# Gated cross-attention layer followed by one selected feed-forward weight

A Trainium2 kernel in raw Bass, and a series of changes to it. Each change is traced through the code, then its result is given.

The kernel folds the attention weights once, then moves `NT` row tiles of `x` through a software pipeline in which `steps` gives every engine the same sequence of steps. The tensor engine forms scores, attention sums and, for each pair of tiles, seven feed-forward products in the PSUM places `chain`, `side_sum` and `cross`; the last two tiles go through `lone`. The scalar and vector engines make the high and low fp16 halves of each pair's operands in stages such as `x2s`, the sync queue transposes them into `x2T`, and the vector engine adds each finished product into `xr`. All order between engines comes from counted semaphores such as `f_done`, `f_added`, `x2_hi`, `x2_lo` and `x2T_turned`, whose targets are the pair's number times a fixed count per pair, plus a place within the pair.

## The inputs

The reference program's inputs, by name, type and shape:

~~~text
x: float32 [4, 2048, 512]
ctx_768: float32 [4, 77, 384]
g_xattn: float32 [1]
g_ffn: float32 [1]
L0_xattn_Wq: float32 [512, 1024]
L0_xattn_Wk: float32 [384, 1024]
L0_xattn_Wv: float32 [384, 1024]
L0_xattn_Wo: float32 [1024, 512]
L0_xattn_bo: float32 [512]
L0_ffn_W: float32 [8, 512, 512]
L0_ffn_b: float32 [8, 512]
L0_ffn_logits: float32 [8]
L0_ffn_u: float32 [8]
~~~

## The kernel

This version passes the check below. Parts that the changes do not touch are left out, as marked.

~~~python
from contextlib import ExitStack
import concourse.bass as bass
from concourse import mybir
ALU = mybir.AluOpType
ACT = mybir.ActivationFunctionType
AX = mybir.AxisListType
F32 = mybir.dt.float32
F16 = mybir.dt.float16
U32 = mybir.dt.uint32
P = 128
HEADS = 16
DH = 64
EPS = 1e-5
FOLD_BITS = 7
XN_BITS = 8
PROB_BITS = 14
WF_BITS = 12
FLOOR = 1e-15
def flamingo_layer(nc, x, ctx_in, g_xattn, g_ffn, wq, wk, wv, wo, bo, ffn_w, ffn_b, logits, u, out):
    B, SQ, D = x.shape
    _, J, CD = ctx_in.shape
    ID = HEADS * DH
    HJ = HEADS * J
    NOPS = ffn_w.shape[0]
    KT = D // P
    CT = CD // P
    HP = ID // P
    BJ = B * J
    NQ = SQ // P
    NC = -(-HJ // P)
    PW = 2 * J
    CORE = DH
    REST = J - CORE
    MAIN = HEADS * CORE // P
    BODY = (NC - 1) * P
    TAIL = HJ - BODY
    TH = TAIL // 2
    LOW = NC * P
    KEYS = 2 * NC * P
    SIDE = 4 * P
    FOURS = HP // 2
    assert BODY == (MAIN + 1) * P and TAIL % 2 == 0 and TAIL + TH <= P
    HB = 512 // J
    BANKS = [(h, min(h + HB, HEADS)) for h in range(0, HEADS, HB)]
    NT = B * NQ
    RING = 2 * B
    FIRST = 6
    LOOPS = (NT - 2 - FIRST) // RING
    HD = D // 2
    PAIRS = NT // 2 - 1
    PRODUCTS = 7
    assert B == 4 and D == 512 and len(BANKS) == 3 and (NT - 2 - FIRST) % RING == 0
    with ExitStack() as stack:
        def sb(name, shape, dt=F32):
            return stack.enter_context(nc.sbuf_tensor(name, shape, dt))
        def sem(name):
            return stack.enter_context(nc.semaphore(name))
        class Carve:
            def __init__(self, base):
                self.base, self.at = base, 0
            def take(self, words):
                self.at += words
                return self.base[:, self.at - words:self.at]
        A_WORDS = B * HJ
# ... lines 65 to 80 left out
        MAIN_WORDS = B * 2 * MAIN * D // 2
# ... lines 82 to 87 left out
        def at(start, words):
            return work[:, start:start + words]
# ... lines 90 to 114 left out
        c = Carve(fold_area)
        c.at = A_WORDS
        lone_stage = [c.take(D).bitcast(F16).rearrange("p (s n) -> p s n", s=2) for _ in range(2)]
        lone_turned = [c.take(D).bitcast(F16).rearrange("p (s j k n) -> p s j k n", s=2, j=2, k=2) for _ in range(2)]
        corner_raw = c.take(D).rearrange("p (k n) -> p k n", k=2)
        corner_split = c.take(D).bitcast(F16).rearrange("p (s k n) -> p s k n", s=2, k=2)
        wf_raw = at(x2T_at, KT * D).rearrange("p (k n) -> p k n", k=KT)
        wf_quarter = [[wf_raw[:, 2 * r:2 * r + 2, n * HD:(n + 1) * HD] for n in range(2)] for r in range(2)]
        wf_sum = [room.rearrange("p (k n) -> p k n", k=2) for room in (xr[:, RING - 2, :], xr[:, RING - 1, :], room_b)]
        c = Carve(work)
        c.at = folds
        kT = c.take(HP * BJ).rearrange("p (h n) -> p h n", h=HP)
        wqT = c.take(HP * D).rearrange("p (h n) -> p h n", h=HP)
# ... lines 128 to 139 left out
        VV, WO, KK, WQ, WF = range(5)
        FROM = [0, 6, 11, 16, 19]
        PARTS = [5, 4, 4, 2, 1]
        amax, top, pow2, rcp = red[:, 24:29], red[:, 29:34], red[:, 34:39], red[:, 39:44]
        scale_v, scale_q, scale_f, back_o = red[:, 44:45], red[:, 45:46], red[:, 46:47], red[:, 47:48]
        def part_of(m, n):
            return red[:, FROM[m] + n:FROM[m] + n + 1]
        def parts_of(m):
            return red[:, FROM[m]:FROM[m] + PARTS[m] + 1]
# ... lines 149 to 157 left out
        banks = stack.enter_context(nc.psum_tensor("banks", [P, 8, 512], F32))
        S_BANKS = 4
# ... lines 160 to 194 left out
        s_done, mx_ready, nmx_ready, exp_done = sem("s_done"), sem("mx_ready"), sem("nmx_ready"), sem("exp_done")
        rsum_ready, p_ready, p_hi, p_lo, pT_turned, pad_zeroed = (
            sem("rsum_ready"), sem("p_ready"), sem("p_hi"), sem("p_lo"), sem("pT_turned"), sem("pad_zeroed"))
        p_tail, pT_parts = sem("p_tail"), [sem(f"pT_part{i}") for i in range(3)]
        o_done, x2_ready, x2_stats, x2_var, ve2_ready, x2_rstd, x2n_ready, x2b_ready = (
            sem("o_done"), sem("x2_ready"), sem("x2_stats"), sem("x2_var"), sem("ve2_ready"), sem("x2_rstd"), sem("x2n_ready"), sem("x2b_ready"))
        x2_summed, x2_hi, x2_lo, x2T_turned = sem("x2_summed"), sem("x2_hi"), sem("x2_lo"), sem("x2T_turned")
        f_done, f_added, out_ready = sem("f_done"), sem("f_added"), sem("out_ready")
        x2_lone_hi, x2_lone_lo, f_lone = sem("x2_lone_hi"), sem("x2_lone_lo"), sem("f_lone")
        x2T_high, x2T_low = ([sem(f"{w}{n}") for n in range(2)] for w in ("x2T_high", "x2T_low"))
        corner_loaded, corner_hi, corner_lo = sem("corner_loaded"), sem("corner_hi"), sem("corner_lo")
        block = stack.enter_context(nc.Block())
        def tile(o, m, lag):
            return o + (m + lag) // RING, (m + lag) % RING
        def valid(o):
            return not isinstance(o, int) or 0 <= o < NT // RING
        def nth(o, m, per=1):
            return o * (RING * per) + m * per
        def nth_pair(o, m, per=1):
            return o * (RING // 2 * per) + m // 2 * per
        def number(o, m):
            return o * RING + m if isinstance(o, int) else None
        def is_tile(o, m, *n):
            return number(o, m) in n
        def positive(o, m, back):
            return not isinstance(o, int) or o * RING + m - back >= 0
        def paired(o, m):
            return not isinstance(o, int) or 0 <= o * RING + m < 2 * PAIRS
        def rows_of(o, m):
            return m % B, bass.ds((o * 2 + m // B) * P, P)
        GROUPS = 4
        def group_place(g):
            start = 2 * g * 2 * HD
            count = 1 if g == 3 else 2
            return x2T[:, start:start + count * 2 * HD].rearrange("p (s j k n) -> p s j k n", s=2, j=count, k=2)
        def group_stage(g):
            return x2s[:, 0:2 * (HD if g == 3 else D)].rearrange("p (s n) -> p s n", s=2)
        def operand(i):
            g, j = ((0, 0), (0, 1), (2, 0), (1, 0), (3, 0), (1, 1), (2, 1))[i]
            return group_place(g)[:, :, j]
        def lone_bank(n, half):
            return banks[:, 2 * (n - 2 * PAIRS) + half, 0:HD]
        AS_LOADED, AS_SUMMED = (0, 1, 6), (4, 3, 2, 5)
        def xn_place(o, m):
            return room_b if is_tile(o, m, 0, 1) else xn_late
        def xT_place(o, m):
            return xT_second if is_tile(o, m, 1) else xT
        PIECES = [(0, 2), (2, 3)]
        EARLY = BANKS[1][1] * CORE // P
        def turned_early(o, m):
            return is_tile(o, m, 0, NT - 1)
        def heads_of(piece):
            return BANKS[piece[0]][0], BANKS[piece[1] - 1][1]
        def probs_place(o, m):
            return pT_last if is_tile(o, m, NT - 1) else pT
        def s_bank(m, k):
            h0, h1 = BANKS[k]
            return banks[:, (3 * m + k) % S_BANKS, 0:(h1 - h0) * J]
        def steps(eng, step):
            for n in range(FIRST):
                step(0, n)
            with eng.Fori(0, LOOPS) as o:
                for n in range(RING):
                    step(*tile(o, FIRST, n))
            for n in range(FIRST + LOOPS * RING, NT + 2):
                step(*tile(0, 0, n))
        UNITS = KT * HP
        VALUES = B * FOURS
        ROUND = [0, 4, 6, 2]
        STAGED_VALUES = [3, 6, 9, 12, 14]
        STAGED_KEYS = [3, 7, 11, 15, 19, 23, 25]
        V_PIECES = [(0, 2), (2, 4), (4, 8)]
        V_GROUPS = [(0, 2), (2, 4), (4, 6), (6, 7), (7, 8)]
        PROJECT, REMAINDER, VALUE, SPREAD, TURN, KEY, PASS = range(7)
        VISITS = [(PROJECT, 0), (PROJECT, 1), (PROJECT, 2), (REMAINDER, 0), (VALUE, 0), (PROJECT, 3), (REMAINDER, 1), (VALUE, 1),
# ... lines 270 to 277 left out
        def place_of(kind, n=0):
            return VISITS.index((kind, n))
        def pair_of(kind, n=0):
            return ROUND[place_of(kind, n) % len(ROUND)]
        def visited_last(place):
            last = place - len(ROUND)
            return visited_last(last) if last >= 0 and VISITS[last][0] == PASS else last
        LAST_FOLDED = (1, 2, 3, 0)
        def key_unit(v):
            return (1 + v % 2, v // 2) if v < 2 * HP else ((v // HP + 1) % KT, v % HP)
        def staged(n):
            return n in STAGED_VALUES
        def staged_before(n):
            return sum(m < n for m in STAGED_VALUES)
        def key_staged(v):
            return v in STAGED_KEYS
        def key_staged_before(v):
            return sum(key_staged(n) for n in range(v))
        def highs_after(n):
            return n + 1 - staged_before(n + 1)
        def key_highs_after(v):
            return v + 1 - key_staged_before(v + 1)
        def pair_banks(first):
            return banks[:, first:first + 2, 0:BJ].rearrange("p e (b j) -> p e b j", b=B)
        def pair_of_stage(stage):
            return stage.rearrange("p e (b j) -> p e b j", b=B)
        def pair_of_heads(k, s, h):
# ... lines 305 to 307 left out
        def value_chunks(n, s):
            return vw[:, n // FOURS, s, 2 * (n % FOURS):2 * (n % FOURS) + 2, :]
# ... lines 310 to 312 left out
        def by_head(ap):
            return ap.rearrange("p (h n) -> p h n", n=J)
        def by_core(ap):
            return ap.rearrange("p (h n) -> p h n", n=CORE)
        def by_rest(ap):
            return ap.rearrange("p (h n) -> p h n", n=REST)
        def low(lo, value, scale, hi):
            return nc.vector.scalar_tensor_tensor(out=lo, in0=value, scalar=scale, in1=hi, op0=ALU.mult, op1=ALU.subtract)
        @block.sync
        def _(sp):
            for b in range(B):
                sp.dma_start(ctx_raw[:, b, :], ctx_in[b, :, :]).then_inc(ctx_loaded[b], 16)
            for n, (h0, h1) in enumerate(V_PIECES):
                cols = slice(h0 * P, h1 * P)
                sp.dma_start(wv_raw[:, :, cols], wv.rearrange("(k p) n -> p k n", p=P)[:, :, cols]).then_inc(wv_loaded[n], 16)
            sp.dma_start(pick[0:1, 0:NOPS], logits.rearrange("(a n) -> a n", a=1)).then_inc(small_loaded, 16)
            sp.dma_start(pick[0:1, 8:8 + NOPS], u.rearrange("(a n) -> a n", a=1)).then_inc(small_loaded, 16)
            sp.dma_start(room_b, bo.rearrange("(a n) -> a n", a=1).to_broadcast([P, D])).then_inc(bo_loaded, 16)
            for n in range(4):
                rows = slice(n * HP // 4, (n + 1) * HP // 4)
                sp.dma_start(wo_raw[:, rows, :], wo.rearrange("(h p) n -> p h n", p=P)[:, rows, :]).then_inc(wo_loaded[n], 16)
            for n in range(2):
                cols = slice(n * ID // 2, (n + 1) * ID // 2)
                sp.dma_start(wk_raw[:, :, cols], wk.rearrange("(k p) n -> p k n", p=P)[:, :, cols]).then_inc(wk_loaded[n], 16)
            sp.wait_ge(idx_ready, 1)
            op = sp.value_load(pick_idx[0:1, 0:1], min_val=0, max_val=NOPS - 1)
# ... lines 339 to 343 left out
            def due(semaphore, count):
                sp.wait_ge(semaphore, count)
                sp.sem_inc(turn_due, 1)
# ... lines 347 to 352 left out
            def load_x(ol, ml):
                if positive(ol, ml, RING):
                    sp.wait_ge(out_stored[ml], nth(ol, 0, 16) // RING if isinstance(ol, int) else ol * 16)
                if is_tile(ol, ml, RING - 1):
                    sp.wait_ge(xT_turned, 32)
                batch, rows = rows_of(ol, ml)
                sp.dma_start(xr[:, ml, :], x[batch, rows, :]).then_inc(x_loaded[ml], 16)
            def turn_group(g):
                sp.dma_start_transpose(group_place(g).rearrange("p s j k n -> p (s j k) n"),
                                       group_stage(g).rearrange("p s n -> p (s n)")).then_inc(x2T_turned, 16)
            sp.wait_ge(pads_set, 1)
            for t in range(KT):
                sp.wait_ge(side_lo, 4 * (t + 1))
                sp.dma_start_transpose(vw_side[:, t].rearrange("p b c n -> p (b c) n"),
                                       sides[:, t].rearrange("p b n -> p (b n)")).then_inc(side_turned, 16)
            sp.wait_ge(bo_ready, 3)
# ... lines 369 to 382 left out
            def step(o, m):
                o1, m1 = tile(o, m, 1)
                if m % 2 == 0:
# ... lines 386 to 398 left out
                    if valid(o1) and not is_tile(o, m, 0):
                        turn_x(o1, m1)
                    if is_tile(o, m, NT):
                        turn_lone(NT - 2)
                    if valid(pair[0]) and paired(*pair):
                        due(x2_lo, nth_pair(*pair, GROUPS) + 4)
                        turn_group(3)
                else:
                    pair = tile(o, m, -3)
                    if valid(pair[0]) and paired(*pair):
                        due(x2_lo, nth_pair(*pair, GROUPS) + 1)
                        if positive(*pair, 2):
                            due(f_done, nth_pair(*pair, PRODUCTS) - PRODUCTS + 2)
# ... lines 412 to 419 left out
                if is_tile(o, m, NT - 1):
                    sp.wait_ge(s_done, len(BANKS) * NT)
                    sp.dma_start(corner_raw, ffn_w[bass.ds(op, 1), 0:HD, HD:D].rearrange("o (k p) n -> p (o k) n", p=P)).then_inc(corner_loaded, 16)
                if valid(o):
                    turned = probs_place(o, m)
# ... lines 425 to 449 left out
            def store_pair(o, m):
                sp.wait_ge(f_added, nth_pair(o, m, PRODUCTS) + PRODUCTS)
                for half in range(2):
                    batch, rows = rows_of(o, m + half)
                    sp.dma_start(out[batch, rows, :], xr[:, m + half, :]).then_inc(out_stored[m + half], 16)
            def turn_lone(n):
                place, stage = lone_turned[n - 2 * PAIRS], lone_stage[n - 2 * PAIRS]
                due(x2_lone_hi, n - 2 * PAIRS + 1)
                sp.dma_start_transpose(place[:, 0].rearrange("p j k n -> p (j k) n"), stage[:, 0, :]).then_inc(x2T_high[n - 2 * PAIRS], 16)
                due(x2_lone_lo, n - 2 * PAIRS + 1)
                sp.dma_start_transpose(place[:, 1].rearrange("p j k n -> p (j k) n"), stage[:, 1, :]).then_inc(x2T_low[n - 2 * PAIRS], 16)
            def store_lone(n):
                o, m = tile(0, 0, n)
                batch, rows = rows_of(o, m)
                if n == NT - 1:
                    for half in range(2):
                        cols = slice(half * HD, (half + 1) * HD)
                        sp.wait_ge(out_ready, 2 * (n - 2 * PAIRS) + half + 1)
                        sp.dma_start(out[batch, rows, cols], xr[:, m, cols]).then_inc(out_stored[m], 16)
                else:
                    sp.wait_ge(out_ready, 2 * (n - 2 * PAIRS) + 2)
                    sp.dma_start(out[batch, rows, :], xr[:, m, :]).then_inc(out_stored[m], 16)
            steps(sp, step)
            for r in range(RING):
                sp.wait_ge(out_stored[r], 16 * (NT // RING) + (16 if r == (NT - 1) % RING else 0))
        @block.gpsimd
        def _(pool):
# ... lines 477 to 496 left out
            def side_split(t):
                value, side = side_stage[t % 2], sides[:, t]
                pool.wait_ge(side_staged, 2 * (t + 1))
                nc.gpsimd.tensor_copy(side[:, :, 0:P + TAIL], value).then_inc(side_hi, 1)
                pool.wait_ge(side_hi, t + 1)
                nc.gpsimd.tensor_tensor(side[:, :, 2 * P:3 * P], value[:, :, 0:P], side[:, :, 0:P], ALU.subtract).then_inc(side_lo, 1)
                for n, at in enumerate((P + TAIL, 3 * P + TAIL)):
                    half = slice(P + n * TH, P + (n + 1) * TH)
                    nc.gpsimd.tensor_tensor(side[:, :, at:at + TH], value[:, :, half], side[:, :, half], ALU.subtract).then_inc(side_lo, 1)
                nc.gpsimd.tensor_copy(side[:, :, 3 * P:3 * P + TAIL], side[:, :, P:P + TAIL]).then_inc(side_lo, 1)
            def value_split(n):
# ... lines 508 to 550 left out
            def step(o, m):
                on, mn = tile(o, m, 2)
                o2, m2 = tile(o, m, -2)
                if valid(o2):
                    pool.wait_ge(x2_var, nth(o2, m2) + 1)
                    nc.gpsimd.tensor_tensor(ve2, mv2[:, 1:2], eps, ALU.add).then_inc(ve2_ready, 1)
                    pool.wait_ge(ve2_ready, nth(o2, m2) + 1)
                    nc.gpsimd.tensor_tensor(rstd2, ve2, neg_half, ALU.pow).then_inc(x2_rstd, 1)
                if valid(o2):
                    pool.wait_ge(x2n_ready, nth(o2, m2) + 1)
                if valid(o2) and m % 2 == 1 and paired(o2, m2):
                    pair = nth_pair(o2, m2, GROUPS)
                    left, right = slice(0, HD), slice(HD, D)
                    if positive(o2, m2, 2):
                        pool.wait_ge(x2_lo, pair)
                    nc.gpsimd.tensor_tensor(room_c, room_b[:, left], room_b[:, right], ALU.add).then_inc(x2_summed, 1)
                    pool.wait_ge(x2_summed, pair + 1)
                    nc.gpsimd.tensor_tensor(room_b[:, left], room_a[:, left], room_b[:, left], ALU.subtract).then_inc(x2_summed, 1)
                    pool.wait_ge(x2_summed, pair + 2)
                    pool.wait_ge(x2_lo, pair + 1)
                    nc.gpsimd.tensor_tensor(room_a[:, left], room_c, room_a[:, left], ALU.subtract).then_inc(x2_summed, 1)
                    pool.wait_ge(x2_summed, pair + 3)
                    nc.gpsimd.tensor_tensor(room_a[:, right], room_a[:, right], room_a[:, left], ALU.subtract).then_inc(x2_summed, 1)
                if valid(o2):
                    if is_tile(o2, m2, 0):
                        pool.wait_ge(bias_ready, 1)
                    if is_tile(o2, m2, NT - 2, NT - 1):
                        pool.wait_ge(x2_lone_lo, number(o2, m2) - 2 * PAIRS + 1)
                    nc.gpsimd.tensor_tensor(xr[:, m2, :], xr[:, m2, :], bias, ALU.add).then_inc(x2b_ready, 1)
                if valid(on):
                    x_scale(on, mn)
                if is_tile(o, m, 0):
                    weights_summed()
            steps(pool, step)
        @block.scalar
        def _(act):
            for b in range(B):
                act.wait_ge(ctxT_done, b + 1)
                nc.scalar.copy(ctxT[:, :, b * J:(b + 1) * J],
                               banks[:, b, 0:CT * J].rearrange("p (k n) -> p k n", k=CT)).then_inc(ctxT_copied, 1)
            act.wait_ge(small_loaded, 32)
            act.wait_ge(pick_step, 2)
            nc.scalar.activation(pick[0:1, 24:32], pick[0:1, 16:24], ACT.Exp, accum_out=pick[0:1, 32:33]).then_inc(pick_step, 1)
# ... lines 594 to 596 left out
            act.wait_ge(pick_step, 5)
            nc.scalar.activation(pick[0:1, 48:56], pick[0:1, 40:48], ACT.Ln, scale=-1.0).then_inc(pick_step, 1)
            act.wait_ge(gates_loaded, 32)
            nc.scalar.activation(gates, gate_in, ACT.Tanh).then_inc(gate_ready, 1)
            def x_normalized(o1, m1):
                act.wait_ge(x_rstd, nth(o1, m1, 2) + 2)
                if not is_tile(o1, m1, 0, 1):
                    act.wait_ge(xT_turned, nth(o1, m1, 16))
                    act.wait_ge(p_lo, nth(o1, m1, 4) - 4)
                nc.scalar.activation(xn_place(o1, m1), xr[:, m1, :], ACT.Identity, bias=nm1, scale=rstd1).then_inc(xn_ready, 1)
            def x_high(o1, m1):
                act.wait_ge(xn_ready, nth(o1, m1) + 1)
                if positive(o1, m1, 1):
                    act.wait_ge(xT_turned, nth(o1, m1, 16))
                nc.scalar.activation(xs[:, 0, :], xn_place(o1, m1), ACT.Copy, scale=2.0 ** XN_BITS).then_inc(x_hi, 1)
            for h0, h1 in V_GROUPS:
                act.wait_ge(v_done, h1)
# ... lines 614 to 620 left out
            act.wait_ge(v_copied, len(V_GROUPS))
            nc.scalar.activation(vT[:, 5:HP, :], vT[:, 5:HP, :], ACT.Copy, scale=scale_v).then_inc(v_scaled_end, 1)
            def side_copied(t):
                act.wait_ge(side_done, 2 * (t + 1))
# ... lines 625 to 628 left out
                for e in range(2):
                    place = side_stage[t % 2].rearrange("p b (i e m) -> p b i e m", i=FOURS, e=2)[:, :, :, e, :]
                    value = banks[:, pair_of(REMAINDER, t) + e, 0:B * HP * REST].rearrange("p (b i m) -> p b i m", b=B, i=FOURS)
                    nc.scalar.copy(place, value).then_inc(side_staged, 1)
            def value_high(n):
                first = pair_of(VALUE, n)
# ... lines 635 to 657 left out
            def copy_q(n):
                first = pair_of(TURN, n)
                act.wait_ge(wqT_done, 2 * n + 2)
                act.wait_ge(scale_q_ready, 1)
                nc.scalar.activation(wqT[:, 2 * n:2 * n + 2, :], banks[:, first:first + 2, :], ACT.Copy, scale=scale_q).then_inc(wqT_copied[n % 2], 1)
            for kind, n in VISITS:
                if kind == PROJECT and n > 0:
# ... lines 665 to 678 left out
            def exponentials(o, m, k):
                h0, h1 = BANKS[k]
                act.wait_ge(nmx_ready, nth(o, m, len(BANKS)) + k + 1)
                o1, m1 = tile(o, m, 1)
                if k == 2 and valid(o1):
                    act.wait_ge(x_lo, nth(o1, m1) + 1)
                for h in range(h0, h1):
                    nc.scalar.activation(probs_of(h, h + 1), s_bank(m, k)[:, (h - h0) * J:(h - h0 + 1) * J], ACT.Exp,
                                         bias=nmx[:, h:h + 1], scale=exp_scale, accum_out=sums[:, h:h + 1]).then_inc(exp_done, 1)
            def probs_high(o, m, n):
                h0, h1 = heads_of(PIECES[n])
                act.wait_ge(p_ready, nth(o, m, 2) + n + 1)
                if not positive(o, m, 1):
                    act.wait_ge(pad_zeroed, 2)
                elif n == 0:
                    act.wait_ge(pT_turned, nth(o, m, 16))
                    if is_tile(o, m, 1):
                        for part_turned in pT_parts:
                            act.wait_ge(part_turned, 16)
                values = by_head(probs_of(h0, h1))
                nc.scalar.activation(by_core(ps[:, h0 * CORE:h1 * CORE]), values[:, :, 0:CORE], ACT.Copy,
                                     scale=2.0 ** PROB_BITS).then_inc(p_hi, 1)
                nc.scalar.activation(by_rest(ps[:, MAIN * P + h0 * REST:MAIN * P + h1 * REST]), values[:, :, CORE:J], ACT.Copy,
                                     scale=2.0 ** PROB_BITS).then_inc(p_hi, 1)
            def group_high(g, value):
                nc.scalar.activation(group_stage(g)[:, 0, :], value, ACT.Copy, scale=2.0 ** XN_BITS).then_inc(x2_hi, 1)
            def group_high_of(o, m, g):
                if positive(o, m, 2) or g > 0:
                    act.wait_ge(x2T_turned, nth_pair(o, m, 16 * GROUPS) + 16 * g)
                if g == 0:
                    act.wait_ge(x2n_ready, nth(o, m) + 1)
                    if is_tile(o, m, 0):
                        act.wait_ge(wf_lo, PRODUCTS)
                    group_high(0, room_a)
                elif g == 1:
                    act.wait_ge(x2n_ready, nth(o, m) + 2)
                    act.wait_ge(x2_summed, nth_pair(o, m, GROUPS) + 2)
                    group_high(1, room_b)
                elif g == 2:
                    act.wait_ge(x2_summed, nth_pair(o, m, GROUPS) + 4)
                    group_high(2, room_a)
                else:
                    group_high(3, room_c)
            def lone_high(n):
                act.wait_ge(x2n_ready, n + 1)
                nc.scalar.activation(lone_stage[n - 2 * PAIRS][:, 0, :], room_b if n % 2 else room_a, ACT.Copy,
                                     scale=2.0 ** XN_BITS).then_inc(x2_lone_hi, 1)
            def corner_high():
                act.wait_ge(corner_loaded, 16)
                nc.scalar.activation(corner_split[:, 0], corner_raw, ACT.Copy, scale=scale_f).then_inc(corner_hi, 1)
            def weights_high(places):
                (b11, b12), (b21, b22) = wf_quarter
# ... lines 731 to 733 left out
                for i in places:
                    if i == 4:
                        act.wait_ge(wf_summed, 4)
                    part = (b11, b21, t2, b12, t1, t4, b22)[i]
                    nc.scalar.activation(wf_split[:, i, 0], part, ACT.Copy, scale=scale_f).then_inc(wf_hi, 1)
            def step(o, m):
                o1, m1 = tile(o, m, 1)
                pair = tile(o, m, -4 if m % 2 == 0 else -3)
                grouped = valid(pair[0]) and paired(*pair)
                if is_tile(o, m, NT + 1):
                    lone_high(NT - 1)
                if valid(o1):
                    x_normalized(o1, m1)
                    x_high(o1, m1)
                if grouped:
                    group_high_of(*pair, 2 if m % 2 == 0 else 0)
                if valid(o):
                    exponentials(o, m, 0)
                    exponentials(o, m, 1)
                if is_tile(o, m, 2):
                    act.wait_ge(bias_loaded, 16)
                    act.wait_ge(gate_ready, 1)
                    nc.scalar.activation(bias, bias, ACT.Copy, scale=gates[:, 1:2]).then_inc(bias_ready, 1)
                if grouped:
                    if is_tile(o, m, NT):
                        corner_high()
                        lone_high(NT - 2)
                    group_high_of(*pair, 3 if m % 2 == 0 else 1)
                if valid(o):
                    exponentials(o, m, 2)
                    probs_high(o, m, 0)
                    probs_high(o, m, 1)
                    act.wait_ge(p_hi, nth(o, m, 4) + 4)
                    nc.scalar.copy(ps.rearrange("p (s n) -> p s n", s=2)[:, :, HJ:HJ + TH],
                                   ps[:, BODY:HJ].rearrange("p (s n) -> p s n", s=2)).then_inc(p_tail, 1)
                if is_tile(o, m, 0):
                    weights_high(AS_LOADED)
                if is_tile(o, m, 1):
                    weights_high(AS_SUMMED)
            steps(act, step)
        @block.vector
        def _(dve):
# ... lines 776 to 788 left out
            def part(m, n, data):
                return nc.vector.tensor_reduce(part_of(m, n), data, AX.XY, ALU.max, apply_absolute_value=True).then_inc(parts_ready[m], 1)
# ... lines 791 to 804 left out
            def x_variance():
                nc.vector.bn_aggr(mv1, bn1).then_inc(x_var, 1)
            def x_low(o1, m1):
                dve.wait_ge(x_hi, nth(o1, m1) + 1)
                low(xs[:, 1, :], xn_place(o1, m1), 2.0 ** XN_BITS, xs[:, 0, :]).then_inc(x_lo, 1)
            def value_part(n):
                dve.wait_ge(v_copied, n + 1)
                part(VV, n, vT[:, V_GROUPS[n][0]:V_GROUPS[n][1], :])
# ... lines 813 to 927 left out
            NB = len(BANKS)
# ... lines 929 to 941 left out
            def probs_low(o, m, n):
# ... lines 943 to 946 left out
                cols = slice(h0 * CORE, h1 * CORE)
                low(by_core(lo[:, cols]), values[:, :, 0:CORE], 2.0 ** PROB_BITS, by_core(hi[:, cols])).then_inc(p_lo, 1)
                cols = slice(MAIN * P + h0 * REST, MAIN * P + h1 * REST)
                low(by_rest(lo[:, cols]), values[:, :, CORE:J], 2.0 ** PROB_BITS, by_rest(hi[:, cols])).then_inc(p_lo, 1)
            def attention_sum(o, m):
                dve.wait_ge(o_done, nth(o, m) + 1)
                if not positive(o, m, 1):
                    dve.wait_ge(o_scale_ready, 2)
                nc.vector.scalar_tensor_tensor(out=xr[:, m, :], in0=o_ps, scalar=o_scale, in1=xr[:, m, :],
                                               op0=ALU.mult, op1=ALU.add).then_inc(x2_ready, 1)
                dve.wait_ge(x2_ready, nth(o, m) + 1)
                nc.vector.bn_stats(bn2, xr[:, m, :]).then_inc(x2_stats, 1)
            def x2_variance(o, m):
                nc.vector.bn_aggr(mv2, bn2).then_inc(x2_var, 1)
            def x2_normalized(o, m):
                dve.wait_ge(x2_rstd, nth(o, m) + 1)
                if m % 2 == 1 and not positive(o, m, 2):
                    dve.wait_ge(wf_lo, PRODUCTS)
                elif positive(o, m, 2):
                    dve.wait_ge(x2_lo, nth_pair(o, m, GROUPS) - (1 if m % 2 == 0 else 2))
                nc.vector.tensor_scalar(room_b if m % 2 else room_a, xr[:, m, :], mv2[:, 0:1], rstd2, ALU.subtract, ALU.mult).then_inc(x2n_ready, 1)
            def group_low(g, value):
                low(group_stage(g)[:, 1, :], value, 2.0 ** XN_BITS, group_stage(g)[:, 0, :]).then_inc(x2_lo, 1)
            def group_low_of(o, m, g):
                dve.wait_ge(x2_hi, nth_pair(o, m, GROUPS) + g + 1)
                group_low(g, (room_a, room_b, room_a, room_c)[g])
            def lone_low(n):
                dve.wait_ge(x2_lone_hi, n - 2 * PAIRS + 1)
                low(lone_stage[n - 2 * PAIRS][:, 1, :], room_b if n % 2 else room_a, 2.0 ** XN_BITS,
                    lone_stage[n - 2 * PAIRS][:, 0, :]).then_inc(x2_lone_lo, 1)
            def corner_low():
                dve.wait_ge(corner_hi, 1)
                nc.vector.scalar_tensor_tensor(out=corner_split[:, 1], in0=corner_raw, scalar=scale_f, in1=corner_split[:, 0],
                                               op0=ALU.mult, op1=ALU.subtract).then_inc(corner_lo, 1)
            def added(o, m, i):
                part = (chain, side_sum, chain, cross, chain, cross, chain)[i]
                done = (1, 2, 3, 4, 5, 6, 7)[i]
                tile_half = (0, 0, 1, 1, 1, 1, 0)[i]
                cols = (slice(0, HD), slice(0, HD), slice(0, HD), slice(HD, D), slice(HD, D), slice(0, HD), slice(HD, D))[i]
                half = xr[:, m + tile_half, cols]
                dve.wait_ge(f_done, nth_pair(o, m, PRODUCTS) + done)
                if i == 0:
                    dve.wait_ge(x2b_ready, nth(o, m) + 2)
                    if not positive(o, m, 2):
                        dve.wait_ge(f_scale_ready, 1)
                if i in (1, 5):
                    dve.wait_ge(f_added, nth_pair(o, m, PRODUCTS) + i + (0 if i == 1 else -2))
                if i == 4:
                    dve.wait_ge(f_added, nth_pair(o, m, PRODUCTS) + i)
                nc.vector.scalar_tensor_tensor(out=half, in0=part, scalar=f_scale, in1=half, op0=ALU.mult, op1=ALU.add).then_inc(f_added, 1)
            def lone_output(n, half):
                o, m = tile(0, 0, n)
                cols = slice(half * HD, (half + 1) * HD)
                dve.wait_ge(f_lone, 2 * (n - 2 * PAIRS) + half + 1)
                dve.wait_ge(x2b_ready, n + 1)
                nc.vector.scalar_tensor_tensor(out=xr[:, m, cols], in0=lone_bank(n, half), scalar=f_scale, in1=xr[:, m, cols],
                                               op0=ALU.mult, op1=ALU.add).then_inc(out_ready, 1)
# ... lines 1004 to 1011 left out
            def last_steps():
                pair, left, last = tile(0, 0, NT - 4), tile(0, 0, NT - 2), tile(0, 0, NT - 1)
                added(*tile(0, 0, NT - 6), 6)
                dve.wait_ge(x2_stats, NT - 1)
                x2_variance(*left)
                group_low_of(*pair, 2)
                x2_normalized(*left)
                corner_low()
                lone_low(NT - 2)
                group_low_of(*pair, 3)
                added(*pair, 0)
                attention_sum(*last)
                dve.wait_ge(x2_stats, NT)
                x2_variance(*last)
                added(*pair, 1)
                x2_normalized(*last)
                added(*pair, 2)
                lone_low(NT - 1)
                added(*pair, 3)
                lone_output(NT - 2, 0)
                lone_output(NT - 2, 1)
                for i in range(4, PRODUCTS):
                    added(*pair, i)
                lone_output(NT - 1, 0)
                lone_output(NT - 1, 1)
            def step(o, m):
                if is_tile(o, m, NT):
                    last_steps()
                if is_tile(o, m, NT, NT + 1):
# ... lines 1041 to 1100 left out
        def _(pe):
            def split_products(ps, lhs, rhs, first, last, onto=False):
                for n, (l, r) in enumerate(((0, 0), (0, 1), (1, 0))):
                    mm = nc.tensor.matmul(ps, lhs(l), rhs(r), start=first and n == 0, stop=last and n == 2, skip_group_check=onto)
                return mm
# ... lines 1106 to 1254 left out
            def attention(o, m):
                b, turned, early = m % B, probs_place(o, m), turned_early(o, m)
                turns = 16 if is_tile(o, m, 0) else 32
                if early:
                    pe.wait_ge(pT_parts[0], turns)
                else:
                    pe.wait_ge(pT_turned, nth(o, m, 16) + 16)
                if positive(o, m, 1):
                    pe.wait_ge(x2_ready, nth(o, m))
                else:
                    all_folded()
                    pe.wait_ge(vw_lo, highs_after(VALUES - 1))
                    pe.wait_ge(v_stage_lo, len(STAGED_VALUES))
                    pe.wait_ge(side_turned, 16 * KT)
                    pe.wait_ge(bo_set, 16 * 2 * B)
                def values_of(s, ch):
                    return vw[:, b, s, ch, :] if ch < MAIN else vw_side[:, :, b, 2 * s, :]
                if early:
                    for ch in range(EARLY):
                        for s in range(2):
                            nc.tensor.matmul(o_ps, turned[:, ch, :], values_of(s, ch), start=(ch, s) == (0, 0), stop=False)
                    pe.wait_ge(pT_parts[1], turns)
                    for ch in range(EARLY):
                        nc.tensor.matmul(o_ps, turned[:, NC + ch, :], values_of(0, ch), start=False, stop=False)
                    pe.wait_ge(pT_parts[2], turns)
                    for ch in range(EARLY, NC - 1):
                        for s in range(2):
                            nc.tensor.matmul(o_ps, turned[:, ch, :], values_of(s, ch), start=False, stop=False)
                    pe.wait_ge(pT_turned, nth(o, m, 16) + 16)
                    for ch in range(EARLY, NC - 1):
                        nc.tensor.matmul(o_ps, turned[:, NC + ch, :], values_of(0, ch), start=False, stop=False)
                else:
                    for ch in range(NC - 1):
                        split_products(o_ps, lambda s: turned[:, s * NC + ch, :], lambda s: values_of(s, ch), ch == 0, False)
                rows = TAIL + TH + 1
                for s in range(2):
                    mm = nc.tensor.matmul(o_ps, turned[0:rows, s * NC + NC - 1, :], vw_side[0:rows, :, b, 2 * s + 1, :],
                                          start=False, stop=s == 1)
                mm.then_inc(o_done, 1)
            def product(o, m, i):
                pair = nth_pair(o, m, PRODUCTS)
                place = (chain, side_sum, chain, cross, chain, cross, chain)[i]
                start = i in (0, 1, 3)
                if i == 0:
                    if not positive(o, m, 2):
                        pe.wait_ge(wf_lo, PRODUCTS)
                    else:
                        pe.wait_ge(f_added, pair)
                    pe.wait_ge(x2T_turned, nth_pair(o, m, 16 * GROUPS) + 16)
                if i == 2:
                    pe.wait_ge(x2T_turned, nth_pair(o, m, 16 * GROUPS) + 48)
                if i == 4:
                    pe.wait_ge(x2T_turned, nth_pair(o, m, 16 * GROUPS) + 64)
                if i in (2, 4, 5, 6):
                    pe.wait_ge(f_added, pair + {2: 1, 4: 3, 5: 4, 6: 5}[i])
                x2 = operand(i)
                for k in range(2):
                    mm = split_products(place, lambda s: x2[:, s, k, :], lambda s: wf_split[:, i, s, k, :], start and k == 0, k == 1, i in (2, 4, 5, 6))
                mm.then_inc(f_done, 1)
            def lone(n):
                turned = lone_turned[n - 2 * PAIRS]
                if n == NT - 2:
                    pe.wait_ge(exp_done, HEADS * NT)
                    pe.wait_ge(corner_lo, 1)
                for s in range(2):
                    pe.wait_ge((x2T_high if s == 0 else x2T_low)[n - 2 * PAIRS], 16)
                    for half in range(2):
                        blocks = (wf_split[:, 0], wf_split[:, 1]) if half == 0 else (corner_split, wf_split[:, 6])
                        for j, block in enumerate(blocks):
                            for k in range(2):
                                for r in range(2 - s):
                                    mm = nc.tensor.matmul(lone_bank(n, half), turned[:, s, j, k, :], block[:, r, k, :],
                                                          start=(s, j, k, r) == (0, 0, 0, 0), stop=(s, j, k) == (1, 1, 1))
                        if s == 1:
                            mm.then_inc(f_lone, 1)
            def last_steps():
                pair, last = tile(0, 0, NT - 4), tile(0, 0, NT - 1)
                product(*pair, 0)
                attention(*last)
                product(*pair, 1)
                product(*pair, 2)
                product(*pair, 3)
                lone(NT - 2)
                for i in range(4, PRODUCTS):
                    product(*pair, i)
                lone(NT - 1)
            def step(o, m):
                if is_tile(o, m, NT):
                    last_steps()
                if is_tile(o, m, NT, NT + 1):
                    return
                even = m % 2 == 0
                op, mp = tile(o, m, -1)
                begun = tile(o, m, -4 if even else -5)
                multiplied = valid(begun[0]) and paired(*begun)
                if valid(o):
                    scores(o, m)
                if multiplied:
                    product(*begun, 0 if even else 4)
                    product(*begun, 1 if even else 5)
                if valid(op):
                    attention(op, mp)
                if multiplied and even:
                    product(*begun, 2)
                    product(*begun, 3)
                if multiplied and not even:
                    product(*begun, 6)
            steps(pe, step)
_INS = ["x", "ctx_768", "g_xattn", "g_ffn", "L0_xattn_Wq", "L0_xattn_Wk", "L0_xattn_Wv", "L0_xattn_Wo", "L0_xattn_bo",
        "L0_ffn_W", "L0_ffn_b", "L0_ffn_logits", "L0_ffn_u"]
def kernel(**inputs):
# ... lines 1366 to 1371 left out
    for name in _INS:
        a = np.ascontiguousarray(inputs[name])
        arrays[f"in_{name}"] = a
        args.append(nc.dram_tensor(f"in_{name}", a.shape, mb.dt.from_np(a.dtype), kind="ExternalInput").ap())
    shape = inputs["x"].shape
    args.append(nc.dram_tensor("out_0", shape, mb.dt.float32, kind="ExternalOutput").ap())
# ... lines 1378 to 1381 left out
~~~

## The check

Each version is built for the chip and then run in the instruction-level simulator with its race detector on. The run must end, and the outputs must be finite and agree with the reference within bounds. A version can fail by a data race (a PSUM bank conflict among them), a semaphore race, a deadlock, NaN or inf, wrong values, a read of memory that it has not written, or a refusal by the build. The simulator fills memory that was never written with NaN and refuses most reads of bytes that still belong to an earlier tile.

## Change 1, to the kernel above

~~~diff
--- before.py
+++ after.py
@@ -322,9 +322,6 @@
         def _(sp):
             for b in range(B):
                 sp.dma_start(ctx_raw[:, b, :], ctx_in[b, :, :]).then_inc(ctx_loaded[b], 16)
-            for n, (h0, h1) in enumerate(V_PIECES):
-                cols = slice(h0 * P, h1 * P)
-                sp.dma_start(wv_raw[:, :, cols], wv.rearrange("(k p) n -> p k n", p=P)[:, :, cols]).then_inc(wv_loaded[n], 16)
             sp.dma_start(pick[0:1, 0:NOPS], logits.rearrange("(a n) -> a n", a=1)).then_inc(small_loaded, 16)
             sp.dma_start(pick[0:1, 8:8 + NOPS], u.rearrange("(a n) -> a n", a=1)).then_inc(small_loaded, 16)
             sp.dma_start(room_b, bo.rearrange("(a n) -> a n", a=1).to_broadcast([P, D])).then_inc(bo_loaded, 16)
@@ -584,6 +581,9 @@
             steps(pool, step)
         @block.scalar
         def _(act):
+            for n, (h0, h1) in enumerate(V_PIECES):
+                cols = slice(h0 * P, h1 * P)
+                act.dma_start(wv_raw[:, :, cols], wv.rearrange("(k p) n -> p k n", p=P)[:, :, cols]).then_inc(wv_loaded[n], 16)
             for b in range(B):
                 act.wait_ge(ctxT_done, b + 1)
                 nc.scalar.copy(ctxT[:, :, b * J:(b + 1) * J],
@@ -980,7 +980,8 @@
                                                op0=ALU.mult, op1=ALU.subtract).then_inc(corner_lo, 1)
             def added(o, m, i):
                 part = (chain, side_sum, chain, cross, chain, cross, chain)[i]
-                done = (1, 2, 3, 4, 5, 6, 7)[i]
+                ends = is_tile(o, m, NT - 4)
+                done = ((3, 1, 4, 2, 5, 6, 7) if ends else (1, 2, 3, 4, 5, 6, 7))[i]
                 tile_half = (0, 0, 1, 1, 1, 1, 0)[i]
                 cols = (slice(0, HD), slice(0, HD), slice(0, HD), slice(HD, D), slice(HD, D), slice(0, HD), slice(HD, D))[i]
                 half = xr[:, m + tile_half, cols]
@@ -990,7 +991,7 @@
                     if not positive(o, m, 2):
                         dve.wait_ge(f_scale_ready, 1)
                 if i in (1, 5):
-                    dve.wait_ge(f_added, nth_pair(o, m, PRODUCTS) + i + (0 if i == 1 else -2))
+                    dve.wait_ge(f_added, nth_pair(o, m, PRODUCTS) + i + (0 if i == 1 else -1 if ends else -2))
                 if i == 4:
                     dve.wait_ge(f_added, nth_pair(o, m, PRODUCTS) + i)
                 nc.vector.scalar_tensor_tensor(out=half, in0=part, scalar=f_scale, in1=half, op0=ALU.mult, op1=ALU.add).then_inc(f_added, 1)
@@ -1018,20 +1019,20 @@
                 x2_normalized(*left)
                 corner_low()
                 lone_low(NT - 2)
+                for i in (0, 1, 3):
+                    added(*pair, i)
                 group_low_of(*pair, 3)
-                added(*pair, 0)
                 attention_sum(*last)
                 dve.wait_ge(x2_stats, NT)
                 x2_variance(*last)
-                added(*pair, 1)
+                added(*pair, 2)
                 x2_normalized(*last)
-                added(*pair, 2)
                 lone_low(NT - 1)
-                added(*pair, 3)
+                added(*pair, 4)
                 lone_output(NT - 2, 0)
                 lone_output(NT - 2, 1)
-                for i in range(4, PRODUCTS):
-                    added(*pair, i)
+                added(*pair, 5)
+                added(*pair, 6)
                 lone_output(NT - 1, 0)
                 lone_output(NT - 1, 1)
             def step(o, m):
@@ -1295,6 +1296,10 @@
                 pair = nth_pair(o, m, PRODUCTS)
                 place = (chain, side_sum, chain, cross, chain, cross, chain)[i]
                 start = i in (0, 1, 3)
+                ends = is_tile(o, m, NT - 4)
+                if ends and i in (1, 3):
+                    pe.wait_ge(f_added, pair - PRODUCTS + 6)
+                    pe.wait_ge(x2T_turned, nth_pair(o, m, 16 * GROUPS) + (16 if i == 1 else 32))
                 if i == 0:
                     if not positive(o, m, 2):
                         pe.wait_ge(wf_lo, PRODUCTS)
@@ -1306,7 +1311,7 @@
                 if i == 4:
                     pe.wait_ge(x2T_turned, nth_pair(o, m, 16 * GROUPS) + 64)
                 if i in (2, 4, 5, 6):
-                    pe.wait_ge(f_added, pair + {2: 1, 4: 3, 5: 4, 6: 5}[i])
+                    pe.wait_ge(f_added, pair + {2: 1, 4: 4 if ends else 3, 5: 4, 6: 5}[i])
                 x2 = operand(i)
                 for k in range(2):
                     mm = split_products(place, lambda s: x2[:, s, k, :], lambda s: wf_split[:, i, s, k, :], start and k == 0, k == 1, i in (2, 4, 5, 6))
@@ -1329,11 +1334,11 @@
                             mm.then_inc(f_lone, 1)
             def last_steps():
                 pair, last = tile(0, 0, NT - 4), tile(0, 0, NT - 1)
+                product(*pair, 1)
+                product(*pair, 3)
                 product(*pair, 0)
                 attention(*last)
-                product(*pair, 1)
                 product(*pair, 2)
-                product(*pair, 3)
                 lone(NT - 2)
                 for i in range(4, PRODUCTS):
                     product(*pair, i)
~~~

The `wv` loads move from the sync queue to the scalar queue, and the last pair's products and adds run in a new order with renumbered waits. Two things are to be checked: whether each `f_done` and `f_added` count at `NT - 4` names the intended product or add in the new order, and whether `last_steps` on both engines can advance without a cycle through `group_low_of(*pair, 3)`.

The tensor engine's `last_steps` issues products 1, 3, 0, 2, 4, 5, 6, each ending in `mm.then_inc(f_done, 1)`. Counted within the pair, products 0 to 6 finish as 3, 1, 4, 2, 5, 6, 7, exactly the `ends` tuple. The adds run 0, 1, 3, 2, 4, 5, 6. Product 2 waits for 1 (add 0 has read `chain`), product 4 for 4 (add 2), product 5 for 4 (add 3 has read `cross`), product 6 for 5 (add 4). Add 5 shares its half of `xr` with add 2 and waits for 4, add 2's number; add 4 waits past add 3's 3.

Adds 0, 1 and 3 stand before `group_low_of(*pair, 3)` and need products 1, 3 and 0. Those read groups 0 and 1, `x2T_turned` counts 16 and 32. Products 1 and 3 wait for six of the previous pair's adds, all but add 6, which reads `chain`; product 0 waits for all seven, the seventh being the first call of the vector `last_steps`. Group 3 is read by product 4 alone, whose add comes after that split, so no circle closes. Each `wv` load keeps a single issuer.

Verdict: it passes the check.

Result: the version passed the check.

## Change 2, on top of change 1

This one passes the check and is taken as given; some later changes start from it.

~~~diff
--- before.py
+++ after.py
@@ -118,6 +118,7 @@
         lone_turned = [c.take(D).bitcast(F16).rearrange("p (s j k n) -> p s j k n", s=2, j=2, k=2) for _ in range(2)]
         corner_raw = c.take(D).rearrange("p (k n) -> p k n", k=2)
         corner_split = c.take(D).bitcast(F16).rearrange("p (s k n) -> p s k n", s=2, k=2)
+        last_group = c.take(HD).bitcast(F16).rearrange("p (s n) -> p s n", s=2)
         wf_raw = at(x2T_at, KT * D).rearrange("p (k n) -> p k n", k=KT)
         wf_quarter = [[wf_raw[:, 2 * r:2 * r + 2, n * HD:(n + 1) * HD] for n in range(2)] for r in range(2)]
         wf_sum = [room.rearrange("p (k n) -> p k n", k=2) for room in (xr[:, RING - 2, :], xr[:, RING - 1, :], room_b)]
@@ -202,6 +203,7 @@
         f_done, f_added, out_ready = sem("f_done"), sem("f_added"), sem("out_ready")
         x2_lone_hi, x2_lone_lo, f_lone = sem("x2_lone_hi"), sem("x2_lone_lo"), sem("f_lone")
         x2T_high, x2T_low = ([sem(f"{w}{n}") for n in range(2)] for w in ("x2T_high", "x2T_low"))
+        last_turned = sem("last_turned")
         corner_loaded, corner_hi, corner_lo = sem("corner_loaded"), sem("corner_hi"), sem("corner_lo")
         block = stack.enter_context(nc.Block())
         def tile(o, m, lag):
@@ -227,7 +229,9 @@
             start = 2 * g * 2 * HD
             count = 1 if g == 3 else 2
             return x2T[:, start:start + count * 2 * HD].rearrange("p (s j k n) -> p s j k n", s=2, j=count, k=2)
-        def group_stage(g):
+        def group_stage(g, last=False):
+            if last:
+                return last_group
             return x2s[:, 0:2 * (HD if g == 3 else D)].rearrange("p (s n) -> p s n", s=2)
         def operand(i):
             g, j = ((0, 0), (0, 1), (2, 0), (1, 0), (3, 0), (1, 1), (2, 1))[i]
@@ -354,9 +358,9 @@
                     sp.wait_ge(xT_turned, 32)
                 batch, rows = rows_of(ol, ml)
                 sp.dma_start(xr[:, ml, :], x[batch, rows, :]).then_inc(x_loaded[ml], 16)
-            def turn_group(g):
+            def turn_group(g, last=False):
                 sp.dma_start_transpose(group_place(g).rearrange("p s j k n -> p (s j k) n"),
-                                       group_stage(g).rearrange("p s n -> p (s n)")).then_inc(x2T_turned, 16)
+                                       group_stage(g, last).rearrange("p s n -> p (s n)")).then_inc(last_turned if last else x2T_turned, 16)
             sp.wait_ge(pads_set, 1)
             for t in range(KT):
                 sp.wait_ge(side_lo, 4 * (t + 1))
@@ -399,7 +403,7 @@
                         turn_lone(NT - 2)
                     if valid(pair[0]) and paired(*pair):
                         due(x2_lo, nth_pair(*pair, GROUPS) + 4)
-                        turn_group(3)
+                        turn_group(3, is_tile(o, m, NT))
                 else:
                     pair = tile(o, m, -3)
                     if valid(pair[0]) and paired(*pair):
@@ -757,8 +761,9 @@
                 if grouped:
                     if is_tile(o, m, NT):
                         corner_high()
+                    group_high_of(*pair, 3 if m % 2 == 0 else 1)
+                    if is_tile(o, m, NT):
                         lone_high(NT - 2)
-                    group_high_of(*pair, 3 if m % 2 == 0 else 1)
                 if valid(o):
                     exponentials(o, m, 2)
                     probs_high(o, m, 0)
@@ -965,11 +970,12 @@
                 elif positive(o, m, 2):
                     dve.wait_ge(x2_lo, nth_pair(o, m, GROUPS) - (1 if m % 2 == 0 else 2))
                 nc.vector.tensor_scalar(room_b if m % 2 else room_a, xr[:, m, :], mv2[:, 0:1], rstd2, ALU.subtract, ALU.mult).then_inc(x2n_ready, 1)
-            def group_low(g, value):
-                low(group_stage(g)[:, 1, :], value, 2.0 ** XN_BITS, group_stage(g)[:, 0, :]).then_inc(x2_lo, 1)
+            def group_low(g, value, last=False):
+                stage = group_stage(g, last)
+                low(stage[:, 1, :], value, 2.0 ** XN_BITS, stage[:, 0, :]).then_inc(x2_lo, 1)
             def group_low_of(o, m, g):
                 dve.wait_ge(x2_hi, nth_pair(o, m, GROUPS) + g + 1)
-                group_low(g, (room_a, room_b, room_a, room_c)[g])
+                group_low(g, (room_a, room_b, room_a, room_c)[g], g == 3 and is_tile(o, m, NT - 4))
             def lone_low(n):
                 dve.wait_ge(x2_lone_hi, n - 2 * PAIRS + 1)
                 low(lone_stage[n - 2 * PAIRS][:, 1, :], room_b if n % 2 else room_a, 2.0 ** XN_BITS,
@@ -1019,9 +1025,9 @@
                 x2_normalized(*left)
                 corner_low()
                 lone_low(NT - 2)
+                group_low_of(*pair, 3)
                 for i in (0, 1, 3):
                     added(*pair, i)
-                group_low_of(*pair, 3)
                 attention_sum(*last)
                 dve.wait_ge(x2_stats, NT)
                 x2_variance(*last)
@@ -1309,7 +1315,10 @@
                 if i == 2:
                     pe.wait_ge(x2T_turned, nth_pair(o, m, 16 * GROUPS) + 48)
                 if i == 4:
-                    pe.wait_ge(x2T_turned, nth_pair(o, m, 16 * GROUPS) + 64)
+                    if ends:
+                        pe.wait_ge(last_turned, 16)
+                    else:
+                        pe.wait_ge(x2T_turned, nth_pair(o, m, 16 * GROUPS) + 64)
                 if i in (2, 4, 5, 6):
                     pe.wait_ge(f_added, pair + {2: 1, 4: 4 if ends else 3, 5: 4, 6: 5}[i])
                 x2 = operand(i)
~~~

## Change 3, on top of change 2

~~~diff
--- before.py
+++ after.py
@@ -704,10 +704,11 @@
                                      scale=2.0 ** PROB_BITS).then_inc(p_hi, 1)
                 nc.scalar.activation(by_rest(ps[:, MAIN * P + h0 * REST:MAIN * P + h1 * REST]), values[:, :, CORE:J], ACT.Copy,
                                      scale=2.0 ** PROB_BITS).then_inc(p_hi, 1)
-            def group_high(g, value):
-                nc.scalar.activation(group_stage(g)[:, 0, :], value, ACT.Copy, scale=2.0 ** XN_BITS).then_inc(x2_hi, 1)
+            def group_high(g, value, last=False):
+                nc.scalar.activation(group_stage(g, last)[:, 0, :], value, ACT.Copy, scale=2.0 ** XN_BITS).then_inc(x2_hi, 1)
             def group_high_of(o, m, g):
-                if positive(o, m, 2) or g > 0:
+                last = g == 3 and is_tile(o, m, NT - 4)
+                if (positive(o, m, 2) or g > 0) and not last:
                     act.wait_ge(x2T_turned, nth_pair(o, m, 16 * GROUPS) + 16 * g)
                 if g == 0:
                     act.wait_ge(x2n_ready, nth(o, m) + 1)
@@ -722,7 +723,7 @@
                     act.wait_ge(x2_summed, nth_pair(o, m, GROUPS) + 4)
                     group_high(2, room_a)
                 else:
-                    group_high(3, room_c)
+                    group_high(3, room_c, last)
             def lone_high(n):
                 act.wait_ge(x2n_ready, n + 1)
                 nc.scalar.activation(lone_stage[n - 2 * PAIRS][:, 0, :], room_b if n % 2 else room_a, ACT.Copy,
~~~

`group_high` now writes the last pair's group 3 into `last_group`, and that write no longer waits on `x2T_turned`. Two things are to be checked: whether `room_c` is complete when the scalar engine reads it without that wait, and whether the `fold_area` bytes carved for `last_group` are free of earlier accesses when `group_high` writes them.

Among the printed lines Pool writes `room_c` on one line, `nc.gpsimd.tensor_tensor(room_c, room_b[:, left], room_b[:, right], ALU.add)`, the first of the pair's four `x2_summed` increments. In step `NT` the scalar engine runs `group_high_of(*pair, 2)` first, and that waits for all four. The pair at `NT - 4` is the last for which `paired` holds, so no later sum rewrites `room_c`. The skipped wait, base + 48 on `x2T_turned`, kept `x2s` from being overwritten under group 2's transpose; with `group_high(3, room_c, last)` the write no longer touches `x2s`.

`last_group` takes the `HD` words after `corner_split`, so it overlaps none of the lone or corner buffers. Its write follows `corner_high()`, which waits for `corner_loaded`; that load is issued only after `sp.wait_ge(s_done, len(BANKS) * NT)`, the end of all scores. The stage is used once. `group_low_of` waits for the fourth `x2_hi` before it reads half 0 and writes half 1, and the `due` in front of `turn_group` waits for the fourth `x2_lo`. Both halves are in place when the transpose reads them.

Verdict: it passes the check.

Result: the version passed the check.

## Change 4, on top of change 1

~~~diff
--- before.py
+++ after.py
@@ -1311,7 +1311,7 @@
                 if i == 4:
                     pe.wait_ge(x2T_turned, nth_pair(o, m, 16 * GROUPS) + 64)
                 if i in (2, 4, 5, 6):
-                    pe.wait_ge(f_added, pair + {2: 1, 4: 4 if ends else 3, 5: 4, 6: 5}[i])
+                    pe.wait_ge(f_added, pair + {2: 1, 4: 3, 5: 4, 6: 5}[i])
                 x2 = operand(i)
                 for k in range(2):
                     mm = split_products(place, lambda s: x2[:, s, k, :], lambda s: wf_split[:, i, s, k, :], start and k == 0, k == 1, i in (2, 4, 5, 6))
~~~

Product 4 waits for an `f_added` count of 3 within its pair in every case, where the last pair had waited for 4. Two things are to be checked: whether `operand(4)` has landed in `x2T` before product 4 reads it, and whether `added(*pair, 2)` has finished reading `chain` before product 4 writes it at the last pair.

`operand(4)` is `(3, 0)`, the only operand in group 3. Product 4 still has `pe.wait_ge(x2T_turned, nth_pair(o, m, 16 * GROUPS) + 64)`, which is four transposes of 16, so all four groups have landed in `x2T` before it reads. The first place holds.

At the last pair the vector engine adds in the order 0, 1, 3, 2, 4, 5, 6, so `f_added` reaches 3 within the pair with add 3, and add 2 is the fourth. Product 4 now passes at 3. On the tensor queue only `lone(NT - 2)` lies between product 2 and product 4, and `lone` waits for `exp_done`, `corner_lo` and the lone transposes, none of which follows add 2. Add 2 waits for `f_done` at 4, which is product 2, and then reads `chain`; product 4 accumulates into `chain`. Nothing orders that write after that read. The Trainium skill's page "PSUM — Partial Sum Buffer" makes two engines in one bank and quadrant a collision, and the add could also take in part of product 4.

Verdict: it fails with a data race.

Result: the version failed with a data race.

~~~text
PsumBankConflict: PSUM bank conflict (core 0): DVE READ(banks) and the earlier PE WRITE(banks) both use PSUM bank 5, partitions 0-31, and nothing orders them: the earlier instruction is PE instruction #5787 and engine DVE is only synchronized with PE instructions through #5759. Two engines may not access one 2048-byte PSUM bank within the same 32-partition quadrant at the same time, reads included and whether or not their bytes overlap (here partitions 0-127 on PE and 0-127 on DVE): the bank is one single-ported RAM per partition and the hardware does not arbitrate. On trn2 the NEFF runs to completion and NRT reports TRAINIUM_NC_ERROR_TYPE_PSUM_COLLISION (NRT_EXEC_COMPLETED_WITH_ERR, code 1004), a colliding read can return corrupted data and a colliding Activation or DVE write is mostly dropped; measured for every pairing of a PE write, an Activation read or write and a DVE read or write in one block, clean across quadrants and across banks. Order the two with a semaphore wait, or put them on different banks. (neuron-cc's scheduler fences such pairs, in a pass concourse does not run; Tile serializes the accesses to each PSUM bank.)
[cut]
~~~

## Change 5, on top of change 1

~~~diff
--- before.py
+++ after.py
@@ -1025,14 +1025,15 @@
                 attention_sum(*last)
                 dve.wait_ge(x2_stats, NT)
                 x2_variance(*last)
+                added(*pair, 1)
+                x2_normalized(*last)
                 added(*pair, 2)
-                x2_normalized(*last)
                 lone_low(NT - 1)
-                added(*pair, 4)
+                added(*pair, 3)
                 lone_output(NT - 2, 0)
                 lone_output(NT - 2, 1)
-                added(*pair, 5)
-                added(*pair, 6)
+                for i in range(4, PRODUCTS):
+                    added(*pair, i)
                 lone_output(NT - 1, 0)
                 lone_output(NT - 1, 1)
             def step(o, m):
~~~

The vector engine's `last_steps` gets back the earlier sequence of adds after `x2_variance(*last)`, while the loop over `(0, 1, 3)` before it stays. Two things are to be checked: whether each product of the last pair is added into `xr` exactly once, and whether the `f_added` counts that `product`, `added` and `store_pair` wait for still stand for the adds they need.

The loop `for i in (0, 1, 3):` still runs before `group_low_of(*pair, 3)`. After `x2_variance(*last)` the restored lines run adds 1, 2, 3, 4, 5, 6. That makes nine adds for seven products: add 1 runs twice on the left half of the first tile, add 3 twice on the right half of the second. The outputs would be wrong, but that shows only when they are compared.

The counts break earlier. In the order 0, 1, 3, 1, 2, 3, 4, 5, 6 the fourth `f_added` of the pair is the repeated add 1, and add 2 is the fifth. Product 4 waits for `pair` + 4 to know that add 2 has read `chain`. It now passes after the repeated add 1 and accumulates into `chain`, while add 2, which waits only for product 2 at `f_done` 4, has still to read it. No wait orders the two, so the tensor and vector engines can be in one PSUM bank together, a data race. `store_pair` too would pass its seven after add 4.

Verdict: it fails with a data race.

Result: the version failed with a data race.

~~~text
PsumBankConflict: PSUM bank conflict (core 0): DVE READ(banks) and the earlier PE WRITE(banks) both use PSUM bank 5, partitions 0-31, and nothing orders them: the earlier instruction is PE instruction #5789 and engine DVE is only synchronized with PE instructions through #5759. Two engines may not access one 2048-byte PSUM bank within the same 32-partition quadrant at the same time, reads included and whether or not their bytes overlap (here partitions 0-127 on PE and 0-127 on DVE): the bank is one single-ported RAM per partition and the hardware does not arbitrate. On trn2 the NEFF runs to completion and NRT reports TRAINIUM_NC_ERROR_TYPE_PSUM_COLLISION (NRT_EXEC_COMPLETED_WITH_ERR, code 1004), a colliding read can return corrupted data and a colliding Activation or DVE write is mostly dropped; measured for every pairing of a PE write, an Activation read or write and a DVE read or write in one block, clean across quadrants and across banks. Order the two with a semaphore wait, or put them on different banks. (neuron-cc's scheduler fences such pairs, in a pass concourse does not run; Tile serializes the accesses to each PSUM bank.)
[cut]
~~~

## Change 6, on top of change 2

~~~diff
--- before.py
+++ after.py
@@ -704,10 +704,11 @@
                                      scale=2.0 ** PROB_BITS).then_inc(p_hi, 1)
                 nc.scalar.activation(by_rest(ps[:, MAIN * P + h0 * REST:MAIN * P + h1 * REST]), values[:, :, CORE:J], ACT.Copy,
                                      scale=2.0 ** PROB_BITS).then_inc(p_hi, 1)
-            def group_high(g, value):
-                nc.scalar.activation(group_stage(g)[:, 0, :], value, ACT.Copy, scale=2.0 ** XN_BITS).then_inc(x2_hi, 1)
+            def group_high(g, value, last=False):
+                nc.scalar.activation(group_stage(g, last)[:, 0, :], value, ACT.Copy, scale=2.0 ** XN_BITS).then_inc(x2_hi, 1)
             def group_high_of(o, m, g):
-                if positive(o, m, 2) or g > 0:
+                last = g == 3 and is_tile(o, m, NT - 4)
+                if (positive(o, m, 2) or g > 0) and not last:
                     act.wait_ge(x2T_turned, nth_pair(o, m, 16 * GROUPS) + 16 * g)
                 if g == 0:
                     act.wait_ge(x2n_ready, nth(o, m) + 1)
@@ -761,9 +762,8 @@
                 if grouped:
                     if is_tile(o, m, NT):
                         corner_high()
+                        lone_high(NT - 2)
                     group_high_of(*pair, 3 if m % 2 == 0 else 1)
-                    if is_tile(o, m, NT):
-                        lone_high(NT - 2)
                 if valid(o):
                     exponentials(o, m, 2)
                     probs_high(o, m, 0)
~~~

`group_high` gains a `last` parameter, the last pair's group 3 is written without the `x2T_turned` wait, and `lone_high(NT - 2)` runs before it again. Two things are to be checked: whether `room_c` is complete and the stage written is free when that write starts, and whether the scalar order of `lone_high` and `group_high_of` fits the vector and sync orders without a cycle of waits.

`group_high_of(*pair, 2)` waits for all four `x2_summed` of the pair earlier in step `NT`, so `room_c` is complete. The write itself goes elsewhere than to `last_group`: the last branch of `group_high_of` still reads `group_high(3, room_c)`, the new parameter defaults to `last=False`, and `group_stage(3)` is `x2s[:, 0:2 * HD]`. Group 2's stage is `x2s[:, 0:2 * D]`, which begins with the same bytes, and its transpose raises `x2T_turned` to base + 48. The condition `not last` skips exactly that wait; the scalar engine's previous one asked for base + 32. The `x2n_ready` wait in `lone_high(NT - 2)` reaches back to `group_low_of(*pair, 2)`, which precedes the transpose. The activation can overwrite `x2s` while the transpose reads it, a data race that spoils the operand of product 2.

The second place closes. `lone_high` before group 3 matches `lone_low(NT - 2)` before `group_low_of(*pair, 3)` and `turn_lone(NT - 2)` before `turn_group`. Half 0 of `last_group` has no writer, as in the version it starts from; its readers come after this write.

Verdict: it fails with a data race.

Result: the version failed with a data race.

~~~text
RaceCondition: Single-core race (core 0)
WRITE(work) without proper synchronization with prior op READ(work) that updates x2T_turned to 1968, but this WRITE only waited on x2T_turned >= 1952. The prior op is SDMA packets on HWDGE queue of SP (qSPDynamicHW) engines 0,1,2,3,4,5,6,7,8,9,10,11,12,13,14,15 (#409 on engine 0).
Prior Instruction I-688 :  SP DmaTransposeAnt out=[dt.float16@work_set+28064:[[33184, 128], [128, 8], [1, 128]]] in=[dt.float16@work_set+29600:[[33184, 128], [1, 1024]]] tile_src_rows=16 tile_src_cols=128  update:S[x2T_turned]+=16
Current Instruction I-2250 : ACT Activation out=[dt.float16@work_set+29600:[[33184, 128], [1, 256]]] in=[dt.float32@work_set+15824:[[16592, 128], [1, 256]], 0, 256, 0] func=ActivationFunctionType.Copy  update:S[x2_hi]++1
~~~
